# A change to a kernel

A Trainium2 kernel in raw Bass. Each change is traced through the code before it is run; then its result is given, and at the end why.

## The inputs

From the reference program:

~~~python
kernel_name = 'mk_early_fusion_embed_d1_tok_img2048_r4_3ef0eb'
~~~

The reference program's inputs, by name, type and shape:

~~~text
x: float32 [4, 128, 64, 2]
x_txt: int32 [4, 512]
L0_tok_log_dt: float32 [128, 2]
L0_tok_Lambda: float32 [64, 2]
L0_txt_emb_table: float32 [50257, 128]
L0_txt_conv_w: float32 [128, 128, 3]
L0_txt_conv_b: float32 [128]
L0_txt_spos0: float32 [128, 128]
L0_txt_spos1: float32 [128, 128]
L0_attn_q_weight: float32 [512, 512]
L0_attn_k_weight: float32 [512, 512]
L0_attn_v_weight: float32 [512, 512]
L0_attn_o_weight: float32 [512, 512]
L0_attn_q_bias: float32 [512]
L0_attn_k_bias: float32 [512]
L0_attn_v_bias: float32 [512]
L0_attn_o_bias: float32 [512]
L0_ffn_gate_w: float32 [8, 512]
L0_ffn_gate_b: float32 [8]
L0_ffn_w1: float32 [8, 1024, 512]
L0_ffn_b1: float32 [8, 1024]
L0_ffn_w2: float32 [8, 512, 512]
L0_ffn_b2: float32 [8, 512]
~~~

## The kernel

This version passes the check below. Parts that the changes do not touch are left out, as marked.

~~~python
from contextlib import ExitStack
import numpy as np
import concourse.bass as bass
from concourse import mybir
P = 128
F32 = mybir.dt.float32
BF16 = mybir.dt.bfloat16
I32 = mybir.dt.int32
U32 = mybir.dt.uint32
ALU = mybir.AluOpType
ACT = mybir.ActivationFunctionType
AX = mybir.AxisListType
B, H_SSM, N_SSM, L = 4, 128, 64, 512
D_EMB = 128
COMPS = 5
T = COMPS * P
TOK = B * T
TILES = TOK // P
HEADS, HD = 32, 16
CHUNK = 64
NCH = TOK // CHUNK
IT = L // P
EXP_N, TOPK = 8, 2
EPS_LN = 1e-5
MAGIC = 1.5 * 2.0 ** 23
QMAX = 7.0
STEPS_J, STEPS_I = 32, 16
TRIG = STEPS_J + 2 * STEPS_I
HALF_TURN = np.float32(0.4999998)
class Chain:
    def __init__(self, eng, sem):
        self.eng, self.sem, self.n = eng, sem, 0
    def __call__(self, ins):
        ins.then_inc(self.sem, 1)
        self.n += 1
        self.eng.wait_ge(self.sem, self.n)
def shape_constants():
    c = {}
    c["ident"] = np.eye(P, dtype=np.float32)
    depth = D_EMB // 2
    pos = np.arange(L, dtype=np.float32)[:, None]
    dep = (np.arange(depth, dtype=np.float32)[None, :] / np.float32(depth)).astype(np.float32)
    rates = (np.float32(1.0) / np.power(np.float32(10000.0), dep)).astype(np.float32)
    ang = (pos * rates).astype(np.float32)
    c["posenc"] = np.concatenate([np.sin(ang), np.cos(ang)], axis=-1).astype(np.float32)
    j = np.arange(STEPS_J, dtype=np.float32)
    i = STEPS_J * np.arange(STEPS_I, dtype=np.float32)
    tv = np.concatenate([j, i, i])
    sv = np.concatenate([np.full(STEPS_J, STEPS_J - 1.0), np.full(2 * STEPS_I, float(L - STEPS_J))])
    top = np.arange(P) < N_SSM
    turns = np.zeros((P, 3), np.float32)
    turns[top] = (0.25, 0.25, 0.5)
    turns[~top] = (0.0, 0.5, -0.25)
    c["ssm_steps"] = np.broadcast_to(np.stack([tv, sv]), (P, 2, TRIG)).astype(np.float32)
    quarter = np.broadcast_to(np.array([0.0, np.pi / 2, 0.0], np.float32), (P, 3))
    c["ssm_phase"] = np.stack([turns, turns * np.float32(2 * np.pi), turns + HALF_TURN, turns - HALF_TURN, quarter],
                              axis=1).astype(np.float32)
    half = (np.arange(NCH)[:, None] % 2 == (np.arange(P)[None, :] >= CHUNK)).astype(np.float32)
    own = (np.arange(NCH)[:, None] // 2 == np.arange(TILES)[None, :]).astype(np.float32)
    c["tilesel"] = (half[:, None, :] * own[:, :, None]).astype(np.float32)
    c["batchsel"] = np.ascontiguousarray(c["tilesel"][:T // CHUNK, :COMPS])
    c["expert_no"] = np.arange(EXP_N, dtype=np.float32) - EXP_N
    c["unit_no"] = np.arange(UNITS, dtype=np.float32)
    c["lane_no"] = np.arange(P, dtype=np.float32)
    c["col_no"] = np.arange(COLS, dtype=np.float32)
    c["tile_no"] = np.arange(TILES, dtype=np.float32) + 1
    c["tri"] = (np.arange(P)[:, None] < np.arange(P)[None, :]).astype(np.float32)
    return c
def early_fusion_kernel(nc, a, out):
    ctx = ExitStack()
    with ctx:
        def sb(name, shape, dt=F32, c=ctx):
            return c.enter_context(nc.sbuf_tensor(name, shape, dt))
        def dram(name, shape, dt=F32):
            return nc.dram_tensor(name, shape, dt, kind="Internal").ap()
        d_q = dram("d_q", (3, B * L, T), BF16)
        d_k = dram("d_k", (3, B * L, T), BF16)
        d_v = dram("d_v", (B * HEADS // 4, P, COMPS, 4 * 32))
        d_o = dram("d_o", (B * HEADS // 4, 4 * 32, T))
# ... lines 80 to 86 stand in the diff
        slot_row = sb("slot_row", [P, COLS], I32)
        slot_prob = sb("slot_prob", [P, COLS])
        ident = sb("ident", [P, P])
        identb = sb("identb", [P, P], BF16)
        ones = sb("ones", [P, P])
        hs = sb("hs", [P, TILES, L])
        wTq = [sb(f"wTq{n}", [P, IT, L], BF16) for n in range(4)]
        sw = sb("sw", [P, 4, IT])
        swrow = sb("swrow", [P, 2, L])
        mv = sb("mv", [P, TILES, 2])
        with nc.cleanup_on_exit():
            build_rows(nc, a, locals())
        project(nc, a, locals())
        shared = sb("shared", [P, 3 * IT * L])
        den = shared[:, 0:2 * IT * T].rearrange("p (n i t) -> p n i t", n=2, i=IT)
        w_first = shared[:].bitcast(BF16)
        s_w = [[ctx.enter_context(nc.semaphore(f"expert_weights{k}_in{c}")) for k in (1, 2)] for c in range(RING)]
        s_acc = ctx.enter_context(nc.semaphore("residual_out"))
        s_xg = [ctx.enter_context(nc.semaphore(f"rows_gathered{c}")) for c in range(RING)]
        xg = [wTq[c][:].rearrange("p i o -> p (i o)").rearrange("p (q x) -> p q x", q=UNIT // P) for c in range(RING)]
        def gather(pool, n):
            for q in range(UNIT // P):
                j = UNIT // P * n + q
                pool.indirect_dma_start(xg[n % RING][:, q], None, d_x2, bass.IndirectOffsetOnAxis(slot_token[:, j:j + 1], 0)
                                        ).then_inc(s_xg[n % RING], 16)
        def load_expert(sp, n, w, free=lambda k: None):
            e = sp.value_load(unit_e[0:1, n:n + 1], min_val=0, max_val=EXP_N - 1)
            for k, at, end in ((0, 0, 2 * WPART), (1, 2 * WPART, 3 * WPART)):
                free(k)
                sp.dma_start(w[:, at:end], d_w[bass.ds(e, 1), :, at:end].rearrange("e p w -> p (e w)")
                             ).then_inc(s_w[n % RING][k], 16)
        middle = ctx.enter_context(ExitStack())
        xT4 = sb("xT4", [P, B, IT, T], c=middle)
        sums = sb("sums", [B * HEADS, T], c=middle)
        s_ctx = [ctx.enter_context(nc.semaphore(f"context_in{b}")) for b in range(B)]
        s_sumin, s_rs, s_rout = (ctx.enter_context(nc.semaphore(n)) for n in ("sums_in", "sums_inverted", "inverses_out"))
        def load_context(sp, b):
            heads = d_o.rearrange("g (h r) t -> (g h) r t", r=32)
            for i in range(IT):
                at = (b * IT + i) * (HEADS // IT)
                sp.dma_start(xT4[:, b, i], heads[at:at + HEADS // IT, 0:HD]).then_inc(s_ctx[b], 16)
        def load_inverses(sp, b):
            for i in range(IT):
                at = (b * IT + i) * (HEADS // IT)
                sp.dma_start(den[:, b % 2, i], d_sum[at:at + HEADS // IT].unsqueeze(1).broadcast_to([HEADS // IT, HD, T])
                             ).then_inc(s_ctx[b], 16)
        attend(nc, a, locals())
        route(nc, a, locals())
        middle.close()
        experts(nc, a, locals())
EARLY = B - 1
def build_rows(nc, a, g):
    ident, identb, ones, hs, wTq, sw, swrow = (g[n] for n in ("ident", "identb", "ones", "hs", "wTq", "sw", "swrow"))
    mv = g["mv"]
    ctx = ExitStack()
    with ctx:
        def sb(name, shape, dt=F32):
            return ctx.enter_context(nc.sbuf_tensor(name, shape, dt))
        def sem(name):
            return nc.alloc_semaphore(name=name)
        TT = L // P
        NT = B * TT
        ids = sb("ids", [P, NT], I32)
        pe_t = sb("pe_t", [P, TT, D_EMB])
        convw = sb("convw", [P, 3, D_EMB])
        convb = sb("convb", [P, 1])
        spos = sb("spos", [P, 2, D_EMB])
        magic = sb("magic", [P, 2])
        negmax = sb("negmax", [P, 2, NT])
        total = sb("total", [P, 2, NT])
        share = sb("share", [P, 2, NT])
        wamax = sb("wamax", [P, 4, IT])
        wrs = sb("wrs", [P, 4, IT])
        emb = sb("emb", [P, NT, D_EMB])
        sel = sb("sel", [P, NT, D_EMB])
        xT = sb("xT", [P, B, L + 2])
        selT = sb("selT", [P, B, L])
        wi = [sb(f"wi{n}", [P, IT, L], BF16) for n in range(4)]
        wnat = [hs[:, n * IT:(n + 1) * IT] for n in range(4)]
        diag = sb("diag", [P, 2, P])
# ... lines 167 to 189 left out
        ring = sb("ring", [P, 2, 3, CH * TRIG])
# ... lines 191 to 207 left out
        BLOCKS = (slice(0, STEPS_J), slice(STEPS_J, STEPS_J + STEPS_I), slice(STEPS_J + STEPS_I, TRIG))
# ... lines 209 to 213 left out
        def _(sp):
# ... lines 215 to 217 left out
            for half in range(2):
                rows = slice(half * N_SSM, (half + 1) * N_SSM)
                sp.dma_start(lam[rows, :], a["L0_tok_Lambda"]).then_inc(s_ssmin, 16)
                sp.dma_start(Wc[rows], a["xT"].rearrange("r n c h -> n r c h")).then_inc(s_ssmin, 16)
# ... lines 222 to 398 left out
        def _(dve):
            chain = Chain(dve, c_dve)
            def ssm_angles(q):
                X0, X1, X2 = tables(q)
                chans = slice(q * CH, (q + 1) * CH)
# ... lines 404 to 545 left out
            rows = hs[:].rearrange("p (c k) l -> p c k l", k=COMPS)[:, :, 0].rearrange("p c (i j) -> p c i j", i=STEPS_I)
            for n in range(4):
                dve.wait_ge(s_kt, n + 1)
                dve.tensor_copy(rows[:, :, :, 8 * n:8 * n + 8], ps[4 + n][:].rearrange("p (j c i) -> p c i j", j=8, c=B))
# ... lines 550 to 628 left out
class GroupQuantizer:
# ... lines 630 to 633 left out
        def sem(name):
            return ctx.enter_context(nc.semaphore(f"{name}{tag}"))
        self.n = n = batches * self.NB
        self.ident, self.ones, self.ps_t, self.ps_b = ident, ones, ps_t, ps_b
        self.mx, self.mn, self.u, self.up, self.F, self.s, self.ncb = (sb(x, [P, IT, n]) for x in (
            "qmx", "qmn", "qu", "qup", "qF", "qs", "qncb"))
# ... lines 640 to 650 left out
    def columns(self, b):
        return slice(b * self.NB, (b + 1) * self.NB)
# ... lines 653 to 707 left out
def project(nc, a, g):
# ... lines 709 to 712 left out
    with ctx:
        def sb(name, shape, dt=F32):
            return ctx.enter_context(nc.sbuf_tensor(name, shape, dt))
        def sem(name):
            return ctx.enter_context(nc.semaphore(name))
# ... lines 718 to 785 left out
        def _(act):
# ... lines 787 to 802 left out
            for half in range(2):
                rows = slice(half * CHUNK, (half + 1) * CHUNK)
                act.copy(gtok[rows], g[rows, :, half]).then_inc(s_gtok, 1)
# ... lines 806 to 945 left out
def attend(nc, a, g):
# ... lines 947 to 950 left out
    GH = 4
# ... lines 952 to 965 left out
    R = 4
# ... lines 967 to 969 left out
    with ctx:
        def sb(name, shape, dt=F32):
            return ctx.enter_context(nc.sbuf_tensor(name, shape, dt))
        def sem(name):
            return ctx.enter_context(nc.semaphore(name))
# ... lines 975 to 1013 left out
        def _(sp):
            def load(i, c):
                n, u = num(i, c), c % R
                rows = n * (GH * HD)
                for at, (q_part, k_part) in enumerate(PARTS):
                    part_rows = slice(at * HD, (at + 1) * HD)
                    for dst, src, part in ((qs, d_q, q_part), (ks, d_k, k_part)):
                        sp.dma_start(dst[u][part_rows].rearrange("p h t -> p (h t)"),
                                     src[part, bass.ds(rows, GH * HD)].rearrange("(c h) t -> c (h t)", h=GH)
# ... lines 1023 to 1080 left out
        def _(pe):
            def first_pass(i, c, slot, static=False, turn=TURN):
# ... lines 1083 to 1096 left out
                q = slice(qt * P, (qt + 1) * P)
# ... lines 1098 to 1104 left out
            def second_pass(i, c, s, static=False):
# ... lines 1106 to 1112 left out
                k = slice(kt * P, (kt + 1) * P)
# ... lines 1114 to 1120 left out
            def add_values(i, c, kt):
# ... lines 1122 to 1126 left out
                for at, n in PIECES:
                    for h in range(GH):
                        rows = slice(32 * h, 32 * h + 32)
                        col = 512 * h + at if at < 512 else 512 * GH + REST * h
                        mm = pe.matmul(pv[rows, at:at + n], vs[u][:, kt, rows], src[:, col:col + n],
# ... lines 1132 to 1229 left out
UNITS = (TOK * TOPK - EXP_N) // UNIT + EXP_N
COLS = UNITS * UNIT // P
def route(nc, a, g):
    ident, ones, hs, wTq, swrow = (g[n] for n in ("ident", "ones", "hs", "wTq", "swrow"))
    d_o, d_x2, d_sum, xT, den, sums = (g[n] for n in ("d_o", "d_x2", "d_sum", "xT4", "den", "sums"))
    load_expert, w_first, d_acc, s_acc = g["load_expert"], g["w_first"], g["d_acc"], g["s_acc"]
# ... lines 1236 to 1238 left out
    LATE = slice(EARLY * HEADS, B * HEADS)
# ... lines 1240 to 1242 left out
    with ctx:
        def sb(name, shape, dt=F32):
            return ctx.enter_context(nc.sbuf_tensor(name, shape, dt))
        def sem(name):
            return ctx.enter_context(nc.semaphore(name))
# ... lines 1248 to 1301 left out
        def _(sp):
# ... lines 1303 to 1327 left out
            for b in range(B):
# ... lines 1329 to 1333 left out
                sp.dma_start(d_acc[b * T:(b + 1) * T].rearrange("(c p) l -> p c l", p=P),
# ... lines 1335 to 1360 left out
        def _(act):
            for b in range(B):
                act.wait_ge(s_var, b + 1)
                tiles = slice(b * COMPS, (b + 1) * COMPS)
# ... lines 1365 to 1378 left out
        def _(pe):
# ... lines 1380 to 1432 left out
            for k, cols in enumerate((slice(0, 2), slice(2, NS))):
# ... lines 1434 to 1439 left out
        def _(dve):
            chain = Chain(dve, c_dve)
            for what, b in ORDER:
                tiles = slice(b * COMPS, (b + 1) * COMPS)
# ... lines 1444 to 1456 left out
                elif what == "o":
                    for half in range(2):
                        rows = slice(half * CHUNK, (half + 1) * CHUNK)
                        chain(dve.tensor_copy(quant.gtok[rows, tiles],
                                              quant.gb[rows, b].rearrange("p (t h) -> p t h", h=2)[:, :, half]))
# ... lines 1462 to 1490 left out
            chain(dve.tensor_tensor(lg[:], ps[:, 7, 0:TILES * EXP_N].rearrange("p (t e) -> p t e", e=EXP_N),
                                    gbias[:].unsqueeze(1).broadcast_to([P, TILES, EXP_N]), ALU.add))
            for top, sel_m in ((m1, M1), (m2, M2)):
                chain(dve.tensor_reduce(top[:], lg[:], AX.X, ALU.max))
                chain(dve.tensor_tensor(wk[:], lg[:], spread(top[:]), ALU.is_equal))
                chain(dve.tensor_tensor(wk[:], wk[:], no8, ALU.mult))
                chain(dve.tensor_reduce(ix[:], wk[:], AX.X, ALU.min))
                chain(dve.tensor_tensor(sel_m[:], no8, spread(ix[:]), ALU.is_equal))
                if top is m1:
                    chain(dve.scalar_tensor_tensor(lg[:], sel_m[:], -3e38, lg[:], ALU.mult, ALU.add))
            dve.tensor_tensor(wk2[:], M1[:], M2[:], ALU.add).then_inc(s_m, 1)
            dve.tensor_tensor(m2[:], m2[:], m1[:], ALU.subtract).then_inc(s_d, 1)
            dve.wait_ge(s_e, 1)
            chain(dve.tensor_scalar(m1[:], m2[:], 1.0, None, ALU.add))
            chain(dve.reciprocal(prob[:, 0:TILES], m1[:]))
            chain(dve.tensor_tensor(prob[:, TILES:], m2[:], prob[:, 0:TILES], ALU.mult))
            chain(dve.tensor_copy(pparts[:, 0], prob[:]))
            chain(dve.tensor_tensor(prest, prob[:], pparts[:, 0], ALU.subtract))
            chain(dve.tensor_copy(pparts[:, 1], prest))
            chain(dve.tensor_tensor(pparts[:, 2], prest, pparts[:, 1], ALU.subtract))
            dve.wait_ge(s_rank, 1)
            chain(dve.tensor_copy(wk[:], ps[:, 1, 0:TILES * EXP_N].rearrange("p (t e) -> p t e", e=EXP_N)))
            cur, nxt, step = wk, lg, 1
            while step < TILES:
                chain(dve.tensor_copy(nxt[:, 0:step], cur[:, 0:step]))
                chain(dve.tensor_tensor(nxt[:, step:], cur[:, step:], cur[:, 0:TILES - step], ALU.add))
                cur, nxt, step = nxt, cur, 2 * step
            total, units, incl, first = (e[:] for e in e8)
            chain(dve.tensor_scalar(units, cur[:, TILES - 1], 1.0 / UNIT, 0.5 - 0.5 / UNIT, ALU.mult, ALU.add))
            chain(dve.tensor_scalar(units, units, MAGIC, MAGIC, ALU.add, ALU.subtract))
            chain(dve.tensor_copy(incl, units))
            for e in range(1, EXP_N):
                chain(dve.tensor_tensor(incl[:, e:e + 1], incl[:, e - 1:e], units[:, e:e + 1], ALU.add))
            chain(dve.tensor_tensor(first, incl, units, ALU.subtract))
            chain(dve.tensor_scalar(first, first, float(UNIT), None, ALU.mult))
            chain(dve.tensor_tensor(cmp[:], unit_no[:].unsqueeze(2).broadcast_to([1, UNITS, EXP_N]),
                                    incl[0:1].unsqueeze(1).broadcast_to([1, UNITS, EXP_N]), ALU.is_ge))
            chain(dve.tensor_reduce(ue[:], cmp[:], AX.X, ALU.add))
            dve.tensor_scalar(unit_e[:], ue[:], float(EXP_N - 1), None, ALU.min).then_inc(s_unit, 1)
            chain(dve.tensor_tensor(nxt[:, 1:], cur[:, 0:TILES - 1], first.unsqueeze(1).broadcast_to([P, TILES - 1, EXP_N]), ALU.add))
            chain(dve.tensor_copy(nxt[:, 0], first))
            chain(dve.tensor_tensor(nxt[:], nxt[:], ps[:, 0, 0:TILES * EXP_N].rearrange("p (t e) -> p t e", e=EXP_N), ALU.add))
            for k, sel_m in enumerate((M1, M2)):
                chain(dve.tensor_tensor(cur[:], sel_m[:], nxt[:], ALU.mult))
                chain(dve.tensor_reduce(slf[:, k], cur[:], AX.X, ALU.add))
            chain(dve.tensor_scalar(slc[:], slf[:], 1.0 / P, -0.5 + 0.5 / P, ALU.mult, ALU.add))
            chain(dve.tensor_scalar(slc[:], slc[:], MAGIC, MAGIC, ALU.add, ALU.subtract))
            chain(dve.scalar_tensor_tensor(slf[:], slc[:], -float(P), slf[:], ALU.mult, ALU.add))
            pairs_col = slc[:].rearrange("p k t -> p (k t)").unsqueeze(2)
            one_hot = col_is[:, :, NS - 1]
            chain(dve.tensor_tensor(one_hot, col_no[:].unsqueeze(1).broadcast_to([P, PAIRS, COLS]),
                                    pairs_col.broadcast_to([P, PAIRS, COLS]), ALU.is_equal))
            for k in range(TOPK):
                tiles = slice(k * TILES, (k + 1) * TILES)
                chain(dve.tensor_tensor(col_is[:, tiles, 0], one_hot[:, tiles],
                                        tile_no[:].unsqueeze(2).broadcast_to([P, TILES, COLS]), ALU.mult))
            chain(dve.tensor_scalar(col_is[:, :, 1], one_hot, my_lane[:], None, ALU.mult))
            dve.tensor_tensor(lane_is, lane_no.unsqueeze(1).broadcast_to([P, PAIRS, P]),
                              slf[:].rearrange("p k t -> p (k t)").unsqueeze(2).broadcast_to([P, PAIRS, P]),
                              ALU.is_equal).then_inc(s_place, 1)
            def weighted(n):
                return dve.tensor_tensor(col_is[:, :, 2 + n], one_hot,
                                         pparts[:, n].unsqueeze(2).broadcast_to([P, PAIRS, COLS]), ALU.mult)
            chain(weighted(0))
            chain(weighted(1))
            chain(dve.tensor_scalar(no_row[:], my_lane[:], float(TOK + P), None, ALU.add))
            dve.wait_ge(s_token, 1)
            found = ps[:, 2, 0:2 * COLS].rearrange("p (s c) -> p s c", s=2)
            chain(dve.tensor_scalar(idf, found[:, 1], -float(P), None, ALU.add))
            chain(dve.scalar_tensor_tensor(idf, found[:, 0], float(P), idf, ALU.mult, ALU.add))
            dve.tensor_scalar(slot_token[:], idf, 0.0, None, ALU.max).then_inc(s_tok, 1)
            weighted(2).then_inc(s_place, 1)
            chain(dve.tensor_scalar(empty, found[:, 0], 0.0, None, ALU.is_equal))
            chain(dve.scalar_tensor_tensor(slot_row[:], empty, no_row[:], idf, ALU.mult, ALU.add))
            dve.wait_ge(s_token, 2)
            shares = ps[:, 3, 0:3 * COLS].rearrange("p (s c) -> p s c", s=3)
            chain(dve.tensor_copy(slot_prob[:], shares[:, 0]))
            chain(dve.tensor_tensor(slot_prob[:], slot_prob[:], shares[:, 1], ALU.add))
            chain(dve.tensor_tensor(slot_prob[:], slot_prob[:], shares[:, 2], ALU.add))
def experts(nc, a, g):
# ... lines 1571 to 1577 stand in the diff
    with ctx:
        def sb(name, shape, dt=F32):
            return ctx.enter_context(nc.sbuf_tensor(name, shape, dt))
        def sem(name):
            return ctx.enter_context(nc.semaphore(name))
        w_flat = [w_first] + [sb(f"w{c}", [P, 3 * WPART], BF16)[:] for c in range(1, RING)]
        w = [x.rearrange("p (k s i o) -> p k s i o", k=3, s=2, i=IT) for x in w_flat]
        b1 = [sb(f"b1_{c}", [P, 2, IT]) for c in range(RING)]
        b1s = [sb(f"b1s{c}", [P, 2, IT]) for c in range(RING)]
        b2 = [sb(f"b2_{c}", [P, L]) for c in range(RING)]
        b2p = [sb(f"b2p{q}", [P, L]) for q in range(Q)]
        x = [sb(f"x{c}", [P, IT, 2, UNIT], BF16) for c in range(RING)]
        sg = [sb(f"sg{n}", [P, UNIT]) for n in range(2)]
        yf = [sb(f"yf{n}", [P, UNIT]) for n in range(2)]
        y = [sb(f"y{c}", [P, IT, 2, UNIT], BF16) for c in range(RING)]
        OUTS = 2 * Q
        yo = [sb(f"yo{n}", [P, L]) for n in range(OUTS)]
        ps = ctx.enter_context(nc.psum_tensor("p5", [P, 8, 512], F32))
        turned = [ps[:, q].bitcast(BF16).rearrange("p (s t r) -> p t s r", s=2, t=IT) for q in range(Q)]
        s_b = [sem(f"expert_biases_in{c}") for c in range(RING)]
        s_tx, s_xa, s_xd = sem("rows_turned"), sem("rows_copied_scalar"), sem("rows_copied_vector")
# ... lines 1599 to 1605 stand in the diff
        def _(sp):
            def load_weights(n):
                def free(k):
                    if n >= RING and k == 0:
                        sp.wait_ge(s_g1, IT * (n - RING + 1))
                    if n >= RING and k == 1:
                        sp.wait_ge(s_g2, Q * (n - RING + 1))
                load_expert(sp, n, w_flat[n % RING], free=free)
            def load_biases(n):
                c = n % RING
                e = sp.value_load(unit_e[0:1, n:n + 1], min_val=0, max_val=EXP_N - 1)
                if n >= RING:
                    sp.wait_ge(s_yo, Q * (n - RING + 1))
                sp.dma_start(b1[c][:], a["b1P"][bass.ds(e, 1)].rearrange("e p (s o) -> p (e s) o", s=2)).then_inc(s_b[c], 16)
                sp.dma_start(b2[c][:], a["L0_ffn_b2"][bass.ds(e, 1)].rearrange("e o -> (e o)").partition_broadcast(P)
                             ).then_inc(s_b[c], 16)
            load_biases(0)
            for n in range(1, NU):
# ... lines 1624 to 1633 stand in the diff
            for n in range(NU):
                if RING <= n + 2 < NU:
                    pool.wait_ge(s_tx, Q * (n + 2 - RING + 1))
                    gather(pool, n + 2)
# ... lines 1638 to 1645 stand in the diff
        def _(pe):
            def num(i, c):
                return RING * i + c
            def turn(i, c):
                pe.wait_ge(s_xg[c % RING], 16 * Q * (i + c // RING + 1))
                for q in range(Q):
                    for s in range(2):
                        for t in range(IT):
                            mm = pe.transpose(turned[q][:, t, s], xg[c % RING][:, q, s * L + t * P:s * L + (t + 1) * P], identb[:])
                    mm.then_inc(s_tx, 1)
            def unit(i, c, first=False, last=False):
                n = num(i, c)
                pe.wait_ge(s_xa, n + 1)
                pe.wait_ge(s_xd, n + 1)
                pe.wait_ge(s_w[c][0], 16 * (i + 1))
                for o in range(IT):
                    if not first:
                        pe.wait_ge(s_yf, IT * (n - 1) + o + 1)
                    for k in range(2):
                        out = ps[:, 2 + o, k * UNIT:(k + 1) * UNIT]
                        cols = slice(o * P, (o + 1) * P)
                        for t in range(IT):
                            for m, (ws, xs) in enumerate(PRODUCTS):
                                mm = pe.matmul(out, w[c][:, k, ws, t, cols], x[c][:, t, xs], start=t == 0 and m == 0,
                                               stop=t == IT - 1 and m == 2)
                    mm.then_inc(s_g1, 1)
                if not last:
                    turn(i, c + 1)
                pe.wait_ge(s_w[c][1], 16 * (i + 1))
                def second(q, tiles):
                    for t in tiles:
                        if q == 0:
                            pe.wait_ge(s_yl, IT * n + t + 1)
                        for m, (ws, ys) in enumerate(PRODUCTS):
                            mm = pe.matmul(ps[:, 6 + q], y[c][:, t, ys, q * P:(q + 1) * P], w[c][:, 2, ws, t],
                                           start=t == 0 and m == 0, stop=t == IT - 1 and m == 2)
                    if IT - 1 in tiles:
                        mm.then_inc(s_g2, 1)
                for q in range(Q):
                    if not first:
                        pe.wait_ge(s_yo, Q * (n - 1) + q + 1)
                    second(q, range(IT - 1))
                for q in range(Q):
                    second(q, range(IT - 1, IT))
            turn(0, 0)
            for c in range(RING):
                unit(0, c, first=c == 0)
            with pe.Fori(1, NU // RING - 1) as i:
                for c in range(RING):
                    unit(i, c)
            for c in range(RING):
                unit(NU // RING - 1, c, last=c == RING - 1)
        @block.scalar
        def _(act):
            def copy_rows(n):
                act.wait_ge(s_tx, Q * n + 1)
                act.copy(x[n % RING][:, :, :, 0:P], turned[0]).then_inc(s_xa, 1)
            copy_rows(0)
            for n in range(NU):
                c = n % RING
                act.wait_ge(s_bs, 2 * (n + 1))
                for o in range(IT):
                    act.wait_ge(s_g1, IT * n + o + 1)
                    act.activation(sg[o % 2][:], ps[:, 2 + o, 0:UNIT], ACT.Sigmoid, scale=1.702,
                                   bias=b1s[c][:, 0, o:o + 1]).then_inc(s_sg, 1)
                    act.wait_ge(s_yf, IT * n + o + 1)
                    if o == 0 and n >= RING:
                        act.wait_ge(s_g2, Q * (n - RING + 1))
                    act.copy(y[c][:, o, 0], yf[o % 2][:]).then_inc(s_yh, 1)
                if n + 1 < NU:
                    copy_rows(n + 1)
                act.wait_ge(s_b[c], 32 * (n // RING + 1))
                for q in range(Q):
# ... lines 1719 to 1728 stand in the diff
                dve.wait_ge(s_tx, Q * n + 2)
                dve.tensor_copy(x[n % RING][:, :, :, P:2 * P], turned[1]).then_inc(s_xd, 1)
            copy_rows(0)
            for n in range(NU):
                c = n % RING
                dve.wait_ge(s_b[c], 32 * (n // RING + 1))
                dve.tensor_scalar(b1s[c][:, 0], b1[c][:, 0], 1.702, None, ALU.mult).then_inc(s_bs, 1)
                dve.tensor_scalar(b1s[c][:, 1], b1[c][:, 1], 1.0, None, ALU.add).then_inc(s_bs, 1)
                dve.wait_ge(s_bs, 2 * (n + 1))
                for o in range(IT):
                    gate, lin = (ps[:, 2 + o, k * UNIT:(k + 1) * UNIT] for k in range(2))
                    dve.wait_ge(s_sg, IT * n + o + 1)
                    dve.scalar_tensor_tensor(sg[o % 2][:], gate, b1[c][:, 0, o:o + 1], sg[o % 2][:], ALU.add,
                                             ALU.mult).then_inc(s_u, 1)
                    dve.wait_ge(s_u, IT * n + o + 1)
                    dve.scalar_tensor_tensor(yf[o % 2][:], lin, b1s[c][:, 1, o:o + 1], sg[o % 2][:], ALU.add,
                                             ALU.mult).then_inc(s_yf, 1)
                    dve.wait_ge(s_yh, IT * n + o + 1)
                    dve.tensor_tensor(y[c][:, o, 1], yf[o % 2][:], y[c][:, o, 0], ALU.subtract).then_inc(s_yl, 1)
                if n + 1 < NU:
                    copy_rows(n + 1)
                for q in range(Q):
                    j = Q * n + q
                    dve.wait_ge(s_g2, j + 1)
                    dve.wait_ge(s_b2p, j + 1)
                    if j >= OUTS:
                        dve.wait_ge(s_sc, 16 * (j - OUTS + 1))
# ... lines 1756 to 1761 stand in the diff
    nc = _bacc.Bacc("TRN2", target_bir_lowering=False, num_devices=1)
# ... lines 1763 to 1771 stand in the diff
    use += ["L0_ffn_gate_b", "L0_ffn_b2"]
    put = {n: np.ascontiguousarray(inputs[n]) for n in use}
    put["ids"] = np.ascontiguousarray(np.asarray(inputs["x_txt"]).reshape(-1, P).T)
    put["log_dtT"] = np.ascontiguousarray(np.asarray(inputs["L0_tok_log_dt"]).T)
    put["xT"] = np.ascontiguousarray(np.asarray(inputs["x"]).transpose(3, 2, 0, 1))
    put["conv_wT"] = np.ascontiguousarray(np.asarray(inputs["L0_txt_conv_w"]).transpose(2, 1, 0))
    for w in "qk":
        for n in (f"L0_attn_{w}_weight", f"L0_attn_{w}_bias"):
            x = np.asarray(inputs[n])
            put[n] = np.ascontiguousarray(x.reshape(HEADS // 4, 4, HD, -1).swapaxes(1, 2)).reshape(x.shape)
    for w in "qkvo":
        put[f"{w}_wT"] = np.ascontiguousarray(put[f"L0_attn_{w}_weight"].T)
    put["gate_wT"] = np.ascontiguousarray(np.asarray(inputs["L0_ffn_gate_w"]).T)
    w1 = np.asarray(inputs["L0_ffn_w1"]).reshape(EXP_N, L, 2, L)
    put["w1T"] = np.ascontiguousarray(w1.transpose(0, 2, 3, 1))
    put["w2T"] = np.ascontiguousarray(np.asarray(inputs["L0_ffn_w2"]).transpose(0, 2, 1))
    b1 = np.asarray(inputs["L0_ffn_b1"]).reshape(EXP_N, IT, P, 2)
    put["b1P"] = np.ascontiguousarray(b1.transpose(0, 2, 3, 1)).reshape(EXP_N, P, 2 * IT)
    return put | shape_constants()
~~~

## The check

Each version is built for the chip and then run in the instruction-level simulator with its race detector on. The run must end, and the outputs must be finite and agree with the reference within bounds. A version can fail by a data race, a semaphore race, a deadlock, NaN or inf, wrong values, a read of memory that it has not written, or a refusal by the build. The simulator fills memory that was never written with NaN and refuses most reads of bytes that still belong to an earlier tile. The race detector takes semaphore waits and drains, with what follows from them, as order. Queue order serves between TensorE's matmuls and transposes, except in the row-tile case below; on another engine it does not order a compute instruction's write after an earlier compute instruction's read, whatever the distance. It also counts as data races, when nothing orders them, two engines on one PSUM bank and 32-partition quadrant, reads included; two matmuls from different row tiles of one tiling mode into one bank and quadrant; and two Pool instructions in which different Q7 cores both read or both write the same 16 partitions, the cores being counted from each operand's start partition. A wait on an engine's compute instruction covers its earlier compute instructions. Most reads of SBUF or PSUM bytes last written under another tensor's name are refused, padding included.

## Change 1, to the kernel above

~~~diff
--- before.py
+++ after.py
@@ -80,7 +80,7 @@
         d_x2 = dram("d_x2", (TOK, 2 * L), BF16)
         d_sum = dram("d_sum", (B * HEADS, T))
         d_w = dram("d_w", (EXP_N, P, 3 * WPART), BF16)
-        d_acc = dram("d_acc", (TOK + P, L))
+        d_acc = out
         d_bias = dram("d_bias", (B, COMPS, 2, L))
         unit_e = sb("unit_e", [1, UNITS], I32)
         slot_token = sb("slot_token", [P, COLS], I32)
@@ -1571,7 +1571,6 @@
     identb, unit_e, slot_row, slot_prob = (g[n] for n in ("identb", "unit_e", "slot_row", "slot_prob"))
     d_acc, w_first, s_w, s_acc, load_expert, s_xg, xg, gather = (g[n] for n in (
         "d_acc", "w_first", "s_w", "s_acc", "load_expert", "s_xg", "xg", "gather"))
-    rows_out = g["out"].rearrange("b t l -> (b t) l")
     Q = UNIT // P
     NU = UNITS
     ctx = ExitStack()
@@ -1599,7 +1598,7 @@
         s_g1, s_sg, s_u, s_yf, s_yh, s_yl = (sem(n) for n in (
             "first_products", "gates", "gated", "activated", "activated_hi", "activated_lo"))
         s_bs, s_b2p = sem("biases_prepared"), sem("second_bias_weighted")
-        s_g2, s_yo, s_sc, s_out = (sem(n) for n in ("second_products", "rows_ready", "rows_added", "out_written"))
+        s_g2, s_yo, s_sc = (sem(n) for n in ("second_products", "rows_ready", "rows_added"))
         block = ctx.enter_context(nc.Block())
         PRODUCTS = ((0, 0), (0, 1), (1, 0))
         @block.sync
@@ -1624,10 +1623,6 @@
                 load_weights(n)
                 load_biases(n)
             sp.wait_ge(s_sc, 16 * Q * NU)
-            for h in range(0, 4, 2):
-                rows = slice(h * TOK // 4, (h + 1) * TOK // 4)
-                sp.dma_start(rows_out[rows], d_acc[rows]).then_inc(s_out, 16)
-            sp.wait_ge(s_out, 16 * 4)
         @block.gpsimd
         def _(pool):
             pool.wait_ge(s_acc, 16 * B)
@@ -1638,8 +1633,8 @@
                 for q in range(Q):
                     j = Q * n + q
                     pool.wait_ge(s_yo, j + 1)
-                    if j >= 1:
-                        pool.wait_ge(s_sc, 16 * j)
+                    if q == 0 and n >= 1:
+                        pool.wait_ge(s_sc, 16 * Q * n)
                     pool.indirect_dma_start(d_acc, bass.IndirectOffsetOnAxis(slot_row[:, j:j + 1], 0), yo[j % OUTS][:], None,
                                             compute_op=ALU.add).then_inc(s_sc, 16)
         @block.tensor
@@ -1719,10 +1714,6 @@
                     if n >= 1:
                         act.wait_ge(s_yo, Q * (n - 1) + q + 1)
                     act.activation(b2p[q][:], b2[c][:], ACT.Copy, scale=slot_prob[:, Q * n + q:Q * n + q + 1]).then_inc(s_b2p, 1)
-            act.wait_ge(s_sc, 16 * Q * NU)
-            for h in range(1, 4, 2):
-                rows = slice(h * TOK // 4, (h + 1) * TOK // 4)
-                act.dma_start(rows_out[rows], d_acc[rows]).then_inc(s_out, 16)
         @block.vector
         def _(dve):
             def copy_rows(n):
@@ -1756,6 +1747,7 @@
                     dve.scalar_tensor_tensor(yo[j % OUTS][:], ps[:, 6 + q], slot_prob[:, j:j + 1], b2p[q][:], ALU.mult,
                                              ALU.add).then_inc(s_yo, 1)
 _OUT = (B, T, L)
+_OUT_ROWS = (TOK + P, L)
 def kernel(**inputs):
     import concourse.bacc as _bacc
     from concourse.bass_utils import run_bass_kernel_spmd as _run
@@ -1763,9 +1755,9 @@
     arrays, aps = lay_out(inputs), {}
     for name, arr in arrays.items():
         aps[name] = nc.dram_tensor("in_" + name, arr.shape, mybir.dt.from_np(arr.dtype), kind="ExternalInput").ap()
-    out = nc.dram_tensor("out", _OUT, F32, kind="ExternalOutput").ap()
+    out = nc.dram_tensor("out", _OUT_ROWS, F32, kind="ExternalOutput").ap()
     early_fusion_kernel(nc, aps, out)
-    return _run(nc, [{"in_" + n: v for n, v in arrays.items()}], core_ids=[0]).results[0]["out"]
+    return _run(nc, [{"in_" + n: v for n, v in arrays.items()}], core_ids=[0]).results[0]["out"][:TOK].reshape(_OUT)
 def lay_out(inputs):
     use = ["L0_tok_Lambda", "L0_txt_emb_table", "L0_txt_conv_b", "L0_txt_spos0", "L0_txt_spos1"]
     use += [f"L0_attn_{w}_weight" for w in "qkvo"] + [f"L0_attn_{w}_bias" for w in "qkvo"]
~~~

### Trace

1. The hunks in order.
 - `d_acc = out` replaces an internal DRAM tensor of (TOK + P, L).
 - `rows_out` goes.
 - Semaphore `s_out` goes.
 - The SP copy-out and its `s_out` wait go; `sp.wait_ge(s_sc, 16 * Q * NU)` stays.
 - The Pool wait before the accumulating scatters changes from `s_sc >= 16*j` for every j >= 1 to `s_sc >= 16*Q*n` for q == 0 and n >= 1 only.
 - The ACT wait and its copy-outs go.
 - `_OUT_ROWS = (TOK + P, L)` shapes the external output, and the host slices `[:TOK].reshape(_OUT)`.

2. Constants. TOK = 4·640 = 2560 and TILES = 20. `UNITS = (TOK * TOPK - EXP_N) // UNIT + EXP_N`. The matmul splits put `k * UNIT` for two k in one 512-column bank, and `x` is filled by halves `0:P` and `P:2*P`, so UNIT = 256 and Q = 2. UNITS = 5112 // 256 + 8 = 19 + 8 = 27. COLS = 54. OUTS = 4. RING is used as a divisor of NU and its line is not printed; nothing below needs its value.

3. Is the new output tensor shaped as its users expect? `out` is an AP of (2688, 512) in float32. Route writes `d_acc[b * T:(b + 1) * T]` for b = 0..3, rows 0..2559, and Pool starts with `pool.wait_ge(s_acc, 16 * B)`, which covers all four writes. The scatter indexes rows up to 2560 + 127 = 2687, inside the tensor. The host takes 2560 rows and reshapes them to (4, 640, 512), with matching counts. The kernel's `out` has no other printed user after `rows_out` goes. This part holds.

4. Do rows 2560..2687 start from something written? No printed line writes them, before or after the change; the lines left out of route may. They are cut off on the host, so their values cannot reach the compared result.

5. Does the kernel end only after the last addition? SP still waits for s_sc >= 16·2·27 = 864, which is the total of all 54 scatters. The removed ACT wait guarded only the copies removed with it. Completion is covered.

6. The scatter loop by hand. n = 0: q = 0 waits s_yo >= 1 and issues scatter 0; q = 1 waits s_yo >= 2 and issues scatter 1 with no s_sc wait. n = 1: q = 0 waits s_sc >= 32 and issues scatter 2; scatter 3 follows with only s_yo >= 4. n = 13: scatter 26 waits for 416, and 27 waits for nothing on s_sc. n = 26: 52 waits for 832, and 53 has no such wait. So each pair (2n, 2n+1) is in flight together. The s_yo wait orders DVE's production of `yo`, not completion of the earlier scatter. The Trainium skill's DMA page says that two DMAs on one queue or engine are not ordered, and that an accumulate reads its destination and writes it later, so another accumulate on the same bytes needs a wait on the earlier semaphore.

7. Do the two scatters of a pair name a common row? Filled slots do not: a unit belongs to one expert, and M1 and M2 select different experts for a token, since the first choice is pushed down by -3e38. Each token therefore appears once per expert.

8. Empty slots are another matter. `found[:, 0]` and `found[:, 1]` are 0 there, so `idf` = -128. `no_row` = lane + 2560 + 128. `slot_row = empty * no_row + idf` = 2560 + lane. The row depends on the lane alone and not on the column j, so two empty slots on one lane in columns 2n and 2n+1 add into the same row.

9. Does that happen for every routing? There are 27·256 = 6912 slots and 5120 pairs, so 1792 are empty. Slots fill each expert from the front. A unit without a lane empty in both columns has at most 128 empties, and only the eight experts' last units are partly filled, giving at most 1024. Since 1792 is greater, some unit has a lane empty in both columns. Typically the units past the last used one are empty throughout, so both their scatters cover all of rows 2560..2687. The values lost there are unobserved, yet the accesses overlap with nothing ordering them. If the check takes an indirect destination as the whole of `d_acc`, scatters 0 and 1 already conflict.

10. Which other waits relied on one scatter at a time? DVE has `if j >= OUTS: dve.wait_ge(s_sc, 16 * (j - OUTS + 1))` before writing `yo[j % OUTS]`. At j = 4 it waits for 16 and then overwrites `yo[0]`, which scatter 0 reads. Scatters 0 and 1 both add to `s_sc`, so 16 by itself could be a mixture of both, or scatter 1 alone; but DVE has by then waited in `copy_rows(3)` for the turn of `gather(3)`, which Pool issued behind both. At j = 5 the value is 32, both in full, which is sound. At j = 6 it is 48, with scatters 2 and 3 and `gather(4)` behind them. The last such wait is at j = 52, for 784, with scatters 48 and 49. The Trainium skill warns of exactly this sharing of one semaphore by two DMAs in flight. At j = 52 no later gather stands behind the pair, so it is a semaphore race there, and behind it an unordered write of `yo[0]` against a DMA read.

11. The Pool waits themselves (32, 64, ...) are full totals of everything issued, so they stay unambiguous. The gathers wait on `s_tx`, and their own semaphores are untouched.

12. Weighing. The output move is sound. The relaxed wait leaves accumulating scatters of one unit unordered on shared spare rows for every routing, and possibly from scatter 1 on, before DVE reaches its j = 52 wait. The ambiguous wait on `s_sc` at j = 52 is the rival and also leads to a data race on `yo`. The forecast is a data race, with the semaphore race second.

Verdict before the run: it fails with a data race (chance of passing: 6 in 100).

### Result

The version failed with a data race.

~~~text
RaceCondition: Single-core race (core 0)
READ(out) without proper synchronization with prior op WRITE(out) that updates rows_added to 720, but this READ only waited on rows_added >= 704. Both are SDMA packets (numbered per (queue, engine) ring, over the whole run, in the order their producers registered them): prior is packet #166 on SWDGE queue 0 (qPoolDynamic) engine 0; current is packet #167 on SWDGE queue 0 (qPoolDynamic) engine 0: same ring (engine 0), but no packet from #166 up to (not including) #167 carries DMB, and a bit on the later packet itself orders nothing before it. Remedy: DMB on the earlier packet (or one between th [cut]
Prior Instruction I-9167 :  PL DMACopy out=[dt.float32@out_set:[[512, 2688], [1, 512]]] in=[dt.float32@yo0_set:[[512, 128], [1, 512]], dt.int32@slot_row_set+44:[[54, 128], [1, 1]], R[Pool_last_index_9165]] queue=qPoolDynamic mode=Copy oob_is_err=True cce_op=AluOpType.add single_packet=False ant_dge_precooked=False  update:S[rows_added]+=16
Current Instruction I-9171 :  PL DMACopy out=[dt.float32@out_set:[[512, 2688], [1, 512]]] in=[dt.float32@yo1_set:[[512, 128], [1, 512]], dt.int32@slot_row_set+45:[[54, 128], [1, 1]], R[Pool_last_index_9169]] queue=qPoolDynamic mode=Copy oob_is_err=True cce_op=AluOpType.add single_packet=False ant_dge_precooked=False  update:S[rows_added]+=16
~~~

## Trying a fix

Steps 6, 8 and 9 found this fault: `rows_added` is `s_sc`, I-9167 is scatter 44 (update to 720) and I-9171 is scatter 45, covered only by unit 22's wait for 704. The remedy text is cut. Restoring the wait before every scatter also cures step 10's mixed count.

~~~diff
--- before.py
+++ after.py
@@ -1634,6 +1634,6 @@
                     j = Q * n + q
                     pool.wait_ge(s_yo, j + 1)
-                    if q == 0 and n >= 1:
-                        pool.wait_ge(s_sc, 16 * Q * n)
+                    if j >= 1:
+                        pool.wait_ge(s_sc, 16 * j)
                     pool.indirect_dma_start(d_acc, bass.IndirectOffsetOnAxis(slot_row[:, j:j + 1], 0), yo[j % OUTS][:], None,
                                             compute_op=ALU.add).then_inc(s_sc, 16)
~~~

Scatter 45 now waits for 720, the full total through scatter 44, and every other scatter waits likewise, so no two additions are in flight and DVE's waits on `s_sc` count whole scatters. The counts still end at 864, with no circular wait and no added memory. The output move stays. The remaining risk is spare rows 2560 to 2687 of `out`: they may hold unwritten values, but the same kind of rows passed before and the host drops them. Chance of passing: 93 in 100.

The patched version passed the check.

The pass confirms that the restored wait removes the race with the output move kept; the patched version was not run on a chip. It cures the fault and gives up the overlap of a unit's two scatters, that is, the whole relaxation of the Pool wait. "Every other scatter waits likewise" is wrong for scatter 0, which has no `s_sc` wait and needs none. No run tested step 10's mixed count alone.

## Why change 1 failed

The deciding rule is from the Trainium skill's DMA page: an accumulate reads its destination and writes it later, and a shared ring does not order a later read after that write. Before the change, the wait for 16·j ahead of every scatter after the first protected these lines.

On a chip an addition can be lost, but on spare rows that `[:TOK]` cuts off. The same missing wait also lets two scatters share `s_sc` while DVE waits on 784 at j = 52 before reusing `yo[0]`. The page calls such a count unsafe, so wrong results are possible at j = 52; not run.

The trace in hindsight. The forecast was right. Steps 6, 8 and 9 decided it, and they hold: each pair is in flight together, and an empty slot's row depends on the lane alone. The first reported pair is 44 and 45, not 0 and 1, which speaks against step 9's alternative that every scatter counts as touching all of `d_acc`, and favours tracked rows. UNIT = 256 in step 2 was inferred; the failing run's numbers bear out Q = 2 and 54 columns. Step 10's mixed count is real by the DMA page at j = 52, with scatters 48 and 49, but its "or scatter 1 alone" is not: each of the 16 engines posts its increment for scatter 0 before its increment for scatter 1. The mixed count was not what the checker reported; in the patched version only one scatter is in flight, so it is absent. Step 4 left open what the spare rows start from; the patched version shows that those rows bring no failure in the simulator.

To carry over. When a wait between accumulating scatters is thinned out, check whether any two now in flight can name one destination row, padding slots included, and whether other waits on their shared semaphore still stand for full totals.
